# A change to a kernel

A Trainium2 kernel in raw Bass. Each change is traced through the code before it is run; then its result is given, and at the end why.

## The inputs

From the reference program:

~~~python
kernel_name = 'mk_xattn_seq_d2_seqx_r4_d86a6b'
~~~

The reference program's inputs, by name, type and shape:

~~~text
x: float32 [16, 512, 256]
ctx_1024: float32 [16, 64, 256]
itok_BxS_0_255: int32 [16, 512]
L0_xattn_gamma_q: float32 [256]
L0_xattn_gamma_kv: float32 [256]
L0_xattn_Wq: float32 [256, 256]
L0_xattn_Wk: float32 [256, 256]
L0_xattn_Wv: float32 [256, 256]
L0_xattn_Wo: float32 [256, 256]
L1_xattn_Wq: float32 [256, 256]
L1_xattn_bq: float32 [256]
L1_xattn_Wk: float32 [256, 256]
L1_xattn_bk: float32 [256]
L1_xattn_Wv: float32 [256, 256]
L1_xattn_bv: float32 [256]
L1_xattn_Wf: float32 [256, 256]
L1_xattn_bf: float32 [256]
L1_xattn_ln_gamma: float32 [256]
L1_xattn_ln_beta: float32 [256]
~~~

## The kernel

This version passes the check below. Parts that the changes do not touch are left out, as marked.

~~~python
import concourse.bass as bass
from concourse import mybir
from contextlib import ExitStack
B, T, D, K, H = 16, 512, 256, 64, 16
HD = D // H
P = 128
DC = D // P
TT = T // P
PAIRS = H // 2
HPH = H // DC
EPS_RMS = 1.1920929e-07
EPS_DEN = 1e-06
LN_EPS = 1e-05
CT = B * K // P
RING = 4
C_ID, C_HEAD, C_HALF, C_DEN, C_POS, C_END = 0, 128, 136, 138, 234, 236
def xattn_pair(nc: bass.Bass, xT, ctx, ctxT, idx, gq, gkv, wq0T, wk0T, wv0T, wo0T,
               wq1, bq1, wk1, bk1, wv1, bv1, wf1, bf1, ln_g, ln_b, consts, out):
    f32 = mybir.dt.float32
    f32r = mybir.dt.float32r
    i32 = mybir.dt.int32
    ALU = mybir.AluOpType
    ACT = mybir.ActivationFunctionType
    AX = mybir.AxisListType
    es = ExitStack()
    with es:
        def sb(name, shape, dt=f32):
            return es.enter_context(nc.sbuf_tensor(name, shape, dt))
        def sem(name):
            return es.enter_context(nc.semaphore(name))
        cst = sb("cst", [P, C_END])
        ident = cst[:, C_ID:C_ID + P]
        head_mask = cst[:, C_HEAD:C_HEAD + HPH]
        half_mask = cst[:, C_HALF:C_HALF + 2]
        den_sel = cst[:, C_DEN:C_DEN + 96].rearrange("p (s c) -> p s c", s=3)
# ... lines 36 to 44 left out
        x_ring = sb("x_ring", [P, RING, DC, T])
# ... lines 46 to 49 left out
        w_hi = {n: sb("wh_" + n, [P, DC, D], f32r) for n in ("q0", "o0", "q1")}
        w_lo = {n: sb("wl_" + n, [P, DC, D], f32r) for n in ("q0", "o0", "q1")}
        k0_hi = sb("k0_hi", [P, DC, B * K], f32r)
        k0_lo = sb("k0_lo", [P, DC, B * K], f32r)
        kb_hi = sb("kb_hi", [P, DC, HPH * K], f32r)
        kb_lo = sb("kb_lo", [P, DC, HPH * K], f32r)
# ... lines 56 to 60 left out
        x_hi = sb("x_hi", [P, DC, T], f32r)
        x_lo = sb("x_lo", [P, DC, T], f32r)
        q0_hi = sb("q0_hi", [P, DC, T], f32r)
        q0_lo = sb("q0_lo", [P, DC, T], f32r)
        w = sb("w", [P, PAIRS, T])
        den_sb = sb("den_sb", [P, T])
# ... lines 67 to 69 left out
        o_hi = sb("o_hi", [P, DC, T], f32r)
        o_lo = sb("o_lo", [P, DC, T], f32r)
        xp_hi = sb("xp_hi", [P, DC, T], f32r)
        xp_lo = sb("xp_lo", [P, DC, T], f32r)
# ... lines 74 to 88 left out
        xsq, rep_sb, oT, _, xpT, q1T, _, _ = (bufs[:, n, :].rearrange("p (c t) -> p c t", c=DC) for n in range(8))
# ... lines 90 to 102 left out
        ps = es.enter_context(nc.psum_tensor("ps", [P, 8, 512], f32))
# ... lines 104 to 111 left out
        above_ready, mask_ready, xsq_ready, xh_ready, xl_ready = map(sem, (
            "above_ready", "mask_ready", "xsq_ready", "xh_ready", "xl_ready"))
        q0_mm, q0h_ready, q0l_ready, s_mm, relu_done, w_ready = map(sem, (
            "q0_mm", "q0h_ready", "q0l_ready", "s_mm", "relu_done", "w_ready"))
        den_mm, num_mm, den_cp, denT_mm, dmin_ready, dcl_ready, rden_ready = map(sem, (
            "den_mm", "num_mm", "den_cp", "denT_mm", "dmin_ready", "dcl_ready", "rden_ready"))
        rexp_ready, rep_mm, rep_cp, o_ready, oh_ready, ol_ready = map(sem, (
            "rexp_ready", "rep_mm", "rep_cp", "o_ready", "oh_ready", "ol_ready"))
        xp_mm, xp_ready, xph_ready, xpl_ready, q1_mm, q1_ready, sc_mm = map(sem, (
            "xp_mm", "xp_ready", "xph_ready", "xpl_ready", "q1_mm", "q1_ready", "sc_mm"))
        smax_ready, sdiff_ready, ex_ready, ssum_ready, rsum_ready, enf_ready, enh_ready, en_ready = map(sem, (
            "smax_ready", "sdiff_ready", "ex_ready", "ssum_ready", "rsum_ready", "enf_ready", "enh_ready", "en_ready"))
        eT_mm, eT_ready, z_mm = map(sem, ("eT_mm", "eT_ready", "z_mm"))
# ... lines 125 to 128 left out
        FIRST_STEADY, LAST_STEADY = 2, B - 1
        def steps(engine, step):
            step(0, None, None)
            step(1, 0, None)
            with engine.Fori(FIRST_STEADY, LAST_STEADY) as i:
                step(i, i - 1, i - 2)
            step(B - 1, B - 2, B - 3, last=True)
            step(None, B - 1, B - 2)
            step(None, None, B - 1)
        def first(n):
            return isinstance(n, int) and n == 0
        def f32_view(t):
            return t.bitcast(f32)
        RESULTS = ["act"] * 4 + ["act"] * 4 + ["dve"] * 4 + ["act"] * CT + ["dve"] * CT
        K1, V1, K0, V0, VF = 0, 4, 8, 12, 12 + CT
        def copied_until(n, engine):
            return sum(e == engine for e in RESULTS[:n + 1])
        @block.sync
        def _(sp):
            def weight(name, src, done):
                sp.dma_start(raw[name], src.rearrange("(c p) e -> p c e", p=P)).then_inc(done, 16)
            def load(i):
                sp.dma_start(x_ring[:, i % RING, :, :], xT[i].rearrange("(c p) t -> p c t", p=P)).then_inc(x_in, 16)
                sp.dma_start(idx_ring[:, i % RING, :], idx[i].partition_broadcast(P)).then_inc(idx_in, 16)
            for i, v in enumerate((gq, gkv, bq1, bk1, bv1)):
                sp.dma_start(vec[:, i, :], v).then_inc(consts_in, 16)
            sp.dma_start(cst[:, :], consts).then_inc(consts_in, 16)
            weight("k1", wk1, wk1_in)
            sp.dma_start(ctxT_sb, ctxT.rearrange("(c p) n -> p c n", p=P)).then_inc(ctxT_in, 16)
            sp.dma_start(ctx_sb, ctx.rearrange("(t p) d -> p t d", p=P)).then_inc(ctx_in, 16)
            weight("v1", wv1, wv1_in)
            weight("k0", wk0T, w0_in)
# ... lines 161 to 166 left out
            for t, v in ((bf_row, bf1), (lng_row, ln_g), (lnb_row, ln_b)):
                sp.dma_start(t[:, :], v.partition_broadcast(P)).then_inc(w1_in, 16)
            sp.wait_ge(prep_act, copied_until(VF - 1, "act"))
            for half in range(2):
                for odd in range(2):
                    sp.dma_start(v0d[half * K:(half + 1) * K, odd::2, :], v0n[odd * K:(odd + 1) * K, :, :]).then_inc(v0d_in, 16)
            sp.wait_ge(x_in, 16)
            sp.wait_ge(idx_in, 16)
            load(1)
            sp.wait_ge(prep_dve, copied_until(VF + CT - 1, "dve"))
            sp.wait_ge(weights_ready, 3)
            for half in range(2):
                for odd in range(2):
                    sp.dma_start(vfd[half * K:(half + 1) * K, odd::2, :], vfn[odd * K:(odd + 1) * K, :, :]).then_inc(vfd_in, 16)
            for i in range(2, RING):
                sp.wait_ge(x_in, 16 * i)
                sp.wait_ge(idx_in, 16 * i)
                load(i)
            with sp.Fori(1, B - RING + 1) as read:
                sp.wait_ge(mask_ready, read)
                sp.wait_ge(xp_ready, read)
                sp.wait_ge(x_in, 16 * read + 16 * (RING - 1))
                sp.wait_ge(idx_in, 16 * read + 16 * (RING - 1))
                load(read + (RING - 1))
        @block.gpsimd
        def _(pool):
            G = nc.gpsimd
# ... lines 194 to 196 left out
            G.memset(k1T[:, :, B * K:], 0.0).then_inc(k1_padded, 1)
            pool.wait_ge(cms_done, CT)
            G.tensor_scalar(cmean[:, :], cms[:, :], 1.0 / D, EPS_RMS, ALU.mult, ALU.add).then_inc(cmean_done, 1)
            pool.wait_ge(cmean_done, 1)
            pool.wait_ge(half_set, 3)
            G.tensor_tensor(crs[:, :], cmean[:, :], minus_half[:, :], ALU.pow).then_inc(crs_done, 1)
            def build_kblk(f):
                for table, blk in ((k0_hi, kb_hi), (k0_lo, kb_lo)):
                    for g in range(DC):
                        i = G.tensor_tensor(blk[:, g, :].rearrange("p (h k) -> p h k", k=K),
                                            f32_view(table[:, g, bass.ts(f, K)]).unsqueeze(1).broadcast_to([P, HPH, K]),
                                            head_mask.unsqueeze(2).broadcast_to([P, HPH, K]), ALU.mult)
                i.then_inc(kblk_ready, 1)
            def build_vblk(f):
                G.tensor_tensor(vblk[:, :, :].rearrange("p c (j d) -> p c j d", j=2),
                                v0d[:, f, :].rearrange("p (c j d) -> p c j d", j=2, d=HD),
                                half_mask.unsqueeze(1).unsqueeze(3).broadcast_to([P, PAIRS, 2, HD]),
                                ALU.mult).then_inc(vblk_ready, 1)
            def split_x_lo(f):
                pool.wait_ge(xh_ready, f + 1)
                G.tensor_tensor(x_lo[:, :, :], x_ring[:, f % RING, :, :], f32_view(x_hi[:, :, :]), ALU.subtract).then_inc(xl_ready, 1)
            pool.wait_ge(consts_in, 16 * 6)
            split_x_lo(0)
            pool.wait_ge(prep_dve, copied_until(V0 - 1, "dve"))
            build_kblk(0)
            pool.wait_ge(v0d_in, 16 * 4)
            build_vblk(0)
            def step(f, b, n, last=False):
                if n is not None:
                    pool.wait_ge(var_ready, n + 1)
                    G.tensor_tensor(veps[:, :], var[:, :], ln_eps[:, :], ALU.add).then_inc(veps_ready, 1)
                    pool.wait_ge(veps_ready, n + 1)
                    G.tensor_tensor(rstd[:, :], veps[:, :], minus_half[:, 0:TT], ALU.pow).then_inc(rstd_ready, 1)
                    pool.wait_ge(rstd_ready, n + 1)
                    pool.wait_ge(nmean_ready, n + 1)
                    G.tensor_tensor(nbias[:, :], nmean[:, :], rstd[:, :], ALU.mult).then_inc(nbias_ready, 1)
                if f is not None and not last:
                    split_x_lo(f + 1)
                if n is not None:
                    pool.wait_ge(zn_ready, n + 1)
                    if not first(n):
                        pool.wait_ge(out_done, 16 * n)
                    G.tensor_tensor(zo, zn, lng_row[:, :].unsqueeze(1).broadcast_to([P, TT, D]), ALU.mult).then_inc(zg_ready, 1)
                    pool.wait_ge(zg_ready, n + 1)
                    G.tensor_tensor(zo, zo, lnb_row[:, :].unsqueeze(1).broadcast_to([P, TT, D]), ALU.add).then_inc(zo_ready, 1)
                    pool.wait_ge(zo_ready, n + 1)
                    pool.dma_start(out[n].rearrange("(j p) d -> p j d", p=P), zo).then_inc(out_done, 16)
                if f is not None and not last:
                    pool.wait_ge(s_mm, 4 * f + 4)
                    build_kblk(f + 1)
                    pool.wait_ge(num_mm, f + 1)
                    build_vblk(f + 1)
                if f is not None:
                    if b is not None:
                        pool.wait_ge(z_mm, b + 1)
                    else:
                        pool.wait_ge(vfd_in, 16 * 4)
                    G.tensor_tensor(vf_hi[:, :], vfd[:, f, :], zeros[:, :], ALU.add).then_inc(vfh_ready, 1)
            steps(pool, step)
            pool.wait_ge(out_done, 16 * B)
        @block.tensor
        def _(pe):
            mm = nc.tensor.matmul
            def result(n, parts):
                if n >= 4:
                    owner = RESULTS[n - 4]
                    pe.wait_ge(prep_act if owner == "act" else prep_dve, copied_until(n - 4, owner))
                for i, (stationary, moving, cols) in enumerate(parts):
                    last = mm(ps[:, 4 + n % 4, 0:cols], stationary, moving, start=(i == 0), stop=(i == len(parts) - 1))
                last.then_inc(prep_mm, 1)
            def transposed(n0, name, src):
                for e in range(DC):
                    for n in range(2):
                        result(n0 + 2 * e + n, [(raw[name][:, c, e * P:(e + 1) * P], src[:, c, n * 512:(n + 1) * 512], 512)
                                                for c in range(DC)])
# ... lines 272 to 277 left out
            for t in range(CT):
# ... lines 279 to 281 left out
                for c in range(DC):
                    last = nc.tensor.transpose(ps[:, t % 4, c * P:(c + 1) * P], kn[:, t, c * P:(c + 1) * P], ident)
                last.then_inc(knT_mm, 1)
            pe.wait_ge(knT_cp, CT)
            pe.wait_ge(folded, 3)
# ... lines 287 to 289 left out
            pe.wait_ge(w1_in, 16 * 6)
            pe.wait_ge(prep_act, copied_until(K0 - 1, "act"))
            for t in range(CT):
                result(VF + t, [(v1T[:, c, t * P:(t + 1) * P], raw["f1"][:, c, :], D) for c in range(DC)])
            pe.wait_ge(prep_dve, copied_until(VF + CT - 1, "dve"))
            pe.wait_ge(weights_ready, 3)
            pe.wait_ge(k1_padded, 1)
            def split_product(o, hi, lo, m_hi, m_lo, chunks):
                for n, c in enumerate(chunks):
                    mm(o, hi(c), m_hi(c), start=(n == 0), stop=False)
                    mm(o, hi(c), m_lo(c), start=False, stop=False)
                    last = mm(o, lo(c), m_hi(c), start=False, stop=(n == len(chunks) - 1))
                return last
            def project(bank0, name, m_hi, m_lo, done):
                for e in range(DC):
                    last = split_product(ps[:, bank0 + e, :],
                                         lambda c: w_hi[name][:, c, e * P:(e + 1) * P],
                                         lambda c: w_lo[name][:, c, e * P:(e + 1) * P],
                                         lambda c: m_hi[:, c, :], lambda c: m_lo[:, c, :], range(DC))
                last.then_inc(done, 1)
            def scores(f, b, pairs):
                for c in pairs:
                    if c == 2 and b is not None:
                        pe.wait_ge(xp_ready, b + 1)
                    if c >= 4 and c % 2 == 0:
                        pe.wait_ge(relu_done, 4 * f + (c - 4) // 2 + 1)
                    cols = slice((c % 4) * P, (c % 4 + 1) * P)
                    last = split_product(ps[:, c % 4, :], lambda g: kb_hi[:, g, cols], lambda g: kb_lo[:, g, cols],
                                         lambda g: q0_hi[:, g, :], lambda g: q0_lo[:, g, :], [c // 4])
                    if c % 2:
                        last.then_inc(s_mm, 1)
            def step(f, b, n, last=False):
                if f is not None:
                    pe.wait_ge(xh_ready, f + 1)
                    pe.wait_ge(xl_ready, f + 1)
                    project(0, "q0", x_hi, x_lo, q0_mm)
                if b is not None:
                    pe.wait_ge(oh_ready, 2 * b + 2)
                    pe.wait_ge(ol_ready, 2 * b + 2)
                    project(2, "o0", o_hi, o_lo, xp_mm)
                if f is not None:
                    pe.wait_ge(q0h_ready, f + 1)
                    pe.wait_ge(q0l_ready, f + 1)
                    pe.wait_ge(kblk_ready, f + 1)
                    scores(f, b, range(0, 4))
                    scores(f, b, range(4, PAIRS))
                if b is not None:
                    pe.wait_ge(xph_ready, b + 1)
                    pe.wait_ge(xpl_ready, b + 1)
                    if not first(b):
                        pe.wait_ge(zn_ready, b)
                    project(6, "q1", xp_hi, xp_lo, q1_mm)
                def numerators(g):
                    for q in range(4):
                        i = mm(ps[32 * q:32 * q + 32, 4 + g, :], vblk[:, 4 * g + q, :], w[:, 4 * g + q, :],
                               start=True, stop=True)
                    return i
                def denominators(g):
                    for q in range(4):
                        i = mm(ps[32 * q:32 * q + 32, 6, :], den_sel[:, g, :], w[:, 4 * g + q, :],
                               start=(g == 0), stop=(g == DC - 1 and q > 0))
                    return i
                if f is not None:
                    pe.wait_ge(vblk_ready, f + 1)
                    if b is not None:
                        pe.wait_ge(o_ready, 2 * b + 2)
                    pe.wait_ge(w_ready, 4 * f + 2)
                    numerators(0)
                if b is not None:
                    pe.wait_ge(q1_ready, b + 1)
                if f is not None:
                    denominators(0)
                if b is not None:
                    for j in range(TT):
                        for c in range(DC):
                            i = mm(ps[:, 7, j * P:(j + 1) * P], q1T[:, c, j * P:(j + 1) * P],
                                   k1T[:, c, bass.ds(b * K, 2 * K)], start=(c == 0), stop=(c == DC - 1))
                    i.then_inc(sc_mm, 1)
                if f is not None:
                    pe.wait_ge(w_ready, 4 * f + 4)
                    denominators(1)
                    pe.wait_ge(xsq_ready, f + 1)
                    for c in range(DC):
                        i = mm(ps[0:32, 6, :], den_sel[:, 2, :], xsq[:, c, :], start=False, stop=(c == DC - 1))
                    i.then_inc(den_mm, 1)
                    numerators(1).then_inc(num_mm, 1)
                    pe.wait_ge(den_cp, f + 1)
                    for j in range(TT):
                        i = nc.tensor.transpose(ps[:, 6, j * P:(j + 1) * P], den_sb[:, j * P:(j + 1) * P], ident)
                    i.then_inc(denT_mm, 1)
                if b is not None:
                    pe.wait_ge(en_ready, b + 1)
                    for j in range(TT):
                        i = nc.tensor.transpose(ps[:, 7, j * P:(j + 1) * P],
                                                f32_view(en[:, j, :, :]).rearrange("p a k -> p (a k)"), ident)
                    i.then_inc(eT_mm, 1)
                    if f is not None:
                        pe.wait_ge(dcl_ready, f + 1)
                    for j in range(TT):
                        if j == 2:
                            pe.wait_ge(eT_ready, b + 1)
                        for c in range(DC):
                            at = (j % 2) * D + c * P
                            mm(ps[:, 6 + j // 2, at:at + P], xpT[:, c, j * P:(j + 1) * P], ident,
                               is_transpose=True, start=(at == 0), stop=False, skip_group_check=True)
                if f is not None:
                    pe.wait_ge(rexp_ready, f + 1)
                    for g in range(DC):
                        for j in range(TT):
                            i = nc.tensor.transpose(ps[:, 2 + g, j * P:(j + 1) * P], rexp[:, j, g * P:(g + 1) * P], ident)
                        i.then_inc(rep_mm, 1)
                if b is not None:
# ... lines 402 to 410 left out
        def _(act):
            A = nc.scalar.activation
            act.wait_ge(consts_in, 16 * 6)
            act.wait_ge(ctx_in, 16)
            for t in range(CT):
                if t:
                    act.wait_ge(cms_done, t)
                A(csq, ctx_sb[:, t, :], ACT.Square, accum_out=cms[:, t:t + 1]).then_inc(cms_done, 1)
            def copy_out(n, dst, cols, func, **kw):
                act.wait_ge(prep_mm, n + 1)
                return A(dst, ps[:, 4 + n % 4, 0:cols], func, **kw)
            for n0, dst, bias in ((K1, k1T, 3), (V1, v1T, 4)):
# ... lines 423 to 426 left out
            for t in range(CT):
                act.wait_ge(knT_mm, t + 1)
                A(knT[:, :, t * P:(t + 1) * P], ps[:, t % 4, 0:D].rearrange("p (c n) -> p c n", c=DC), ACT.Copy).then_inc(knT_cp, 1)
            for e in range(DC):
                for h in range(2):
                    copy_out(K0 + 2 * e + h, k0_hi[:, e, h * 512:(h + 1) * 512], 512, ACT.Copy).then_inc(k0h_cp, 1)
            for t in range(CT):
                copy_out(V0 + t, v0n[:, t, :], D, ACT.Copy).then_inc(prep_act, 1)
            def split_x_hi(f):
                act.wait_ge(x_in, 16 * f + 16)
                if not first(f):
                    act.wait_ge(q0_mm, f)
                A(x_hi[:, :, :], x_ring[:, f % RING, :, :], ACT.Copy).then_inc(xh_ready, 1)
            def square(f, k):
                act.wait_ge(relu_done, 4 * f + k + 1)
                A(w[:, 2 * k:2 * k + 2, :], w[:, 2 * k:2 * k + 2, :], ACT.Square).then_inc(w_ready, 1)
            split_x_hi(0)
            def step(f, b, n, last=False):
                if f is not None:
                    act.wait_ge(q0_mm, f + 1)
                    A(q0_hi[:, :, :], ps[:, 0:2, :], ACT.Copy).then_inc(q0h_ready, 1)
                    if not last:
                        split_x_hi(f + 1)
                    if not first(f):
                        act.wait_ge(den_mm, f)
                    A(xsq, x_ring[:, f % RING, :, :], ACT.Square).then_inc(xsq_ready, 1)
                if n is not None:
                    act.wait_ge(z_mm, n + 1)
                    act.wait_ge(nbias_ready, n + 1)
                    if not first(n):
                        act.wait_ge(zg_ready, n)
                    for j in range(TT):
                        i = A(zn[:, j, :], ps[:, 6 + j // 2, (j % 2) * D:(j % 2 + 1) * D], ACT.Identity,
                              bias=nbias[:, j:j + 1], scale=rstd[:, j:j + 1])
                    i.then_inc(zn_ready, 1)
                if b is not None:
                    act.wait_ge(xp_ready, b + 1)
                    A(xp_hi[:, :, :], xpT, ACT.Copy).then_inc(xph_ready, 1)
                if f is not None:
                    for k in range(4):
                        square(f, k)
                if b is not None:
                    act.wait_ge(q1_mm, b + 1)
                    for e in range(DC):
                        i = A(q1T[:, e, :], ps[:, 6 + e, :], ACT.Gelu, bias=vec[:, 2, e:e + 1])
                    i.then_inc(q1_ready, 1)
                    act.wait_ge(sdiff_ready, b + 1)
                    A(ex[:, :, :], sdiff[:, :, :], ACT.Exp).then_inc(ex_ready, 1)
                if f is not None:
                    act.wait_ge(den_mm, f + 1)
                    A(den_sb[:, :], ps[:, 6, :], ACT.Copy).then_inc(den_cp, 1)
                if b is not None:
                    act.wait_ge(eT_mm, b + 1)
                    A(eT[:, :], ps[:, 7, :], ACT.Copy).then_inc(eT_ready, 1)
                if f is not None:
                    for g in range(DC):
                        act.wait_ge(rep_mm, 2 * f + g + 1)
                        A(rep_sb[:, g, :], ps[:, 2 + g, :], ACT.Copy).then_inc(rep_cp, 1)
                    for g in range(DC):
                        act.wait_ge(o_ready, 2 * f + g + 1)
                        A(o_hi[:, g, :], oT[:, g, :], ACT.Copy).then_inc(oh_ready, 1)
            steps(act, step)
        @block.vector
        def _(dve):
            V = nc.vector
            dve.wait_ge(consts_in, 16 * 6)
            dve.wait_ge(w0_in, 16 * 3)
            for n, g in (("k0", 1), ("v0", 1), ("q0", 0)):
                for c in range(DC):
                    last = V.tensor_scalar(raw[n][:, c, :], raw[n][:, c, :], vec[:, g, c:c + 1], None, ALU.mult)
                last.then_inc(folded, 1)
            dve.wait_ge(crs_done, 1)
            for t in range(CT):
# ... lines 500 to 502 left out
            for i, n in enumerate(("q0", "o0", "q1")):
                V.tensor_copy(w_hi[n][:, :, :], raw[n]).then_inc(weights_hi, 1)
                dve.wait_ge(weights_hi, i + 1)
                V.tensor_tensor(w_lo[n][:, :, :], raw[n], f32_view(w_hi[n][:, :, :]), ALU.subtract).then_inc(weights_ready, 1)
            for e in range(DC):
                for h in range(2):
                    dve.wait_ge(k0h_cp, 2 * e + h + 1)
                    V.tensor_tensor(k0_lo[:, e, h * 512:(h + 1) * 512], ps[:, 4 + (K0 + 2 * e + h) % 4, :],
                                    f32_view(k0_hi[:, e, h * 512:(h + 1) * 512]), ALU.subtract).then_inc(prep_dve, 1)
            for t in range(CT):
                dve.wait_ge(prep_mm, VF + t + 1)
                V.tensor_tensor(vfn[:, t, :], ps[:, 4 + (VF + t) % 4, 0:D], bf_row[:, :], ALU.add).then_inc(prep_dve, 1)
            def build_mask(f):
                dve.wait_ge(idx_in, 16 * f + 16)
                V.tensor_scalar(above[:, :], idx_ring[:, f % RING, :], pos, -1.0, ALU.subtract, ALU.is_ge).then_inc(above_ready, 1)
                dve.wait_ge(above_ready, f + 1)
                V.scalar_tensor_tensor(mask[:, :], idx_ring[:, f % RING, :], pos1, above[:, :], ALU.is_le, ALU.mult).then_inc(mask_ready, 1)
            build_mask(0)
            def relu_mask(f, k):
                dve.wait_ge(s_mm, 4 * f + k + 1)
                V.scalar_tensor_tensor(w[:, 2 * k:2 * k + 2, :], ps[:, 2 * (k % 2):2 * (k % 2) + 2, :], 0.0,
                                       mask[:, :].unsqueeze(1).broadcast_to([P, 2, T]), ALU.max, ALU.mult).then_inc(relu_done, 1)
            def step(f, b, n, last=False):
                if f is not None:
                    dve.wait_ge(q0h_ready, f + 1)
                    V.tensor_tensor(q0_lo[:, :, :], ps[:, 0:2, :], f32_view(q0_hi[:, :, :]), ALU.subtract).then_inc(q0l_ready, 1)
                if b is not None:
                    dve.wait_ge(xp_mm, b + 1)
                    V.tensor_tensor(xpT, ps[:, 2:4, :], x_ring[:, b % RING, :, :], ALU.add).then_inc(xp_ready, 1)
                if f is not None:
                    dve.wait_ge(mask_ready, f + 1)
                    if not first(f):
                        dve.wait_ge(num_mm, f)
                    relu_mask(f, 0)
                    relu_mask(f, 1)
                if b is not None:
                    dve.wait_ge(vfh_ready, b + 1)
                    V.tensor_tensor(vf_lo[:, :], vfd[:, b, :], f32_view(vf_hi[:, :]), ALU.subtract).then_inc(vf_ready, 1)
                    dve.wait_ge(xph_ready, b + 1)
                    V.tensor_tensor(xp_lo[:, :, :], xpT, f32_view(xp_hi[:, :, :]), ALU.subtract).then_inc(xpl_ready, 1)
                if f is not None:
                    relu_mask(f, 2)
                    relu_mask(f, 3)
                    if not last:
                        build_mask(f + 1)
                if b is not None:
                    dve.wait_ge(sc_mm, b + 1)
                    sc = ps[:, 7, :].rearrange("p (j n) -> p j n", n=P)[:, :, 0:K]
                    def per_row(t):
                        return t[:, :].unsqueeze(2).broadcast_to([P, TT, K])
                    V.tensor_reduce(smax[:, :], sc, AX.X, ALU.max).then_inc(smax_ready, 1)
                    dve.wait_ge(smax_ready, b + 1)
                    V.tensor_tensor(sdiff[:, :, :], sc, per_row(smax), ALU.subtract).then_inc(sdiff_ready, 1)
                    dve.wait_ge(ex_ready, b + 1)
                    V.tensor_reduce(ssum[:, :], ex[:, :, :], AX.X, ALU.add).then_inc(ssum_ready, 1)
                    dve.wait_ge(ssum_ready, b + 1)
                    V.reciprocal(rsum[:, :], ssum[:, :]).then_inc(rsum_ready, 1)
                    dve.wait_ge(rsum_ready, b + 1)
                    V.tensor_tensor(enf[:, :, :], ex[:, :, :], per_row(rsum), ALU.mult).then_inc(enf_ready, 1)
                    dve.wait_ge(enf_ready, b + 1)
                    V.tensor_copy(en[:, :, 0, :], enf[:, :, :]).then_inc(enh_ready, 1)
                    dve.wait_ge(enh_ready, b + 1)
                    V.tensor_tensor(en[:, :, 1, :], enf[:, :, :], f32_view(en[:, :, 0, :]), ALU.subtract).then_inc(en_ready, 1)
                if f is not None:
                    dve.wait_ge(denT_mm, f + 1)
                    dT = ps[:, 6, :].rearrange("p (j q r) -> p j q r", j=TT, q=4)
                    V.tensor_scalar(dmin[:, :], dT[:, :, 0, 4], 16.0 * EPS_DEN / D, 16.0 * EPS_DEN * EPS_RMS,
                                    ALU.mult, ALU.add).then_inc(dmin_ready, 1)
                    dve.wait_ge(dmin_ready, f + 1)
                    for g in range(DC):
                        i = V.tensor_tensor(dcl[:, :, HPH * g:HPH * (g + 1)].rearrange("p j (q i) -> p j q i", i=2),
                                            dT[:, :, :, 2 * g:2 * g + 2],
                                            dmin[:, :].unsqueeze(2).unsqueeze(3).broadcast_to([P, TT, 4, 2]), ALU.max)
                    i.then_inc(dcl_ready, 1)
                    dve.wait_ge(dcl_ready, f + 1)
                    V.reciprocal(rden[:, :, :], dcl[:, :, :]).then_inc(rden_ready, 1)
                    dve.wait_ge(rden_ready, f + 1)
# ... lines 580 to 585 left out
                    for g in range(DC):
                        dve.wait_ge(oh_ready, 2 * f + g + 1)
                        V.tensor_tensor(o_lo[:, g, :], oT[:, g, :], f32_view(o_hi[:, g, :]), ALU.subtract).then_inc(ol_ready, 1)
                if b is not None:
                    dve.wait_ge(z_mm, b + 1)
# ... lines 591 to 595 left out
                    V.tensor_tensor(mean_gap[:, :], mean_e, mean_o, ALU.subtract)
                    V.scalar_tensor_tensor(nmean2[:, :], mean_e, -1.0, mean_o, ALU.mult, ALU.subtract)
                    V.tensor_tensor(m2_sum[:, :], m2_e, m2_o, ALU.add).then_inc(parts_ready, 1)
                    dve.wait_ge(parts_ready, b + 1)
                    V.scalar_tensor_tensor(gap_sq[:, :], mean_gap[:, :], 0.25, mean_gap[:, :], ALU.mult, ALU.mult).then_inc(gap_ready, 1)
                    V.tensor_scalar(nmean[:, :], nmean2[:, :], 0.5, None, ALU.mult).then_inc(nmean_ready, 1)
                    dve.wait_ge(gap_ready, b + 1)
                    V.scalar_tensor_tensor(var[:, :], m2_sum[:, :], 1.0 / D, gap_sq[:, :], ALU.mult, ALU.add).then_inc(var_ready, 1)
            steps(dve, step)
def shape_constants():
    import numpy as np
    c = np.zeros((P, C_END), np.float32)
    r = np.arange(P)
    c[r, C_ID + r] = 1.0
    c[r, C_HEAD + r // HD] = 1.0
    c[r, C_HALF + r // K] = 1.0
    for s in range(2):
        c[r, C_DEN + 32 * s + 2 * s + r // K] = 1.0
    c[:, C_DEN + 64 + 4] = 1.0
    c[:, C_POS] = r % K
    c[:, C_POS + 1] = r % K + 1
    return c
def kernel(**inputs):
# ... lines 619 to 622 left out
    def by_partition(v):
        return np.ascontiguousarray(v.reshape(DC, P).T)
# ... lines 625 to 638 left out
    args = [nc.dram_tensor(k, v.shape, mybir.dt.from_np(v.dtype), kind="ExternalInput").ap() for k, v in arrays.items()]
    args.append(nc.dram_tensor("out", (B, T, D), mybir.dt.float32, kind="ExternalOutput").ap())
# ... lines 641 to 644 left out
~~~

## The check

Each version is built for the chip and then run in the instruction-level simulator with its race detector on. The run must end, and the outputs must be finite and agree with the reference within bounds. A version can fail by a data race, a semaphore race, a deadlock, NaN or inf, wrong values, a read of memory that it has not written, or a refusal by the build. The simulator fills memory that was never written with NaN and refuses most reads of bytes that still belong to an earlier tile. The race detector takes semaphore waits and drains, with what follows from them, as order. Queue order serves between TensorE's matmuls and transposes, except in the row-tile case below; on another engine it does not order a compute instruction's write after an earlier compute instruction's read, whatever the distance. It also counts as data races, when nothing orders them, two engines on one PSUM bank and 32-partition quadrant, reads included; two matmuls from different row tiles of one tiling mode into one bank and quadrant; and two Pool instructions in which different Q7 cores both read or both write the same 16 partitions, the cores being counted from each operand's start partition. A wait on an engine's compute instruction covers its earlier compute instructions. Most reads of SBUF or PSUM bytes last written under another tensor's name are refused, padding included.

## Change 1, to the kernel above

~~~diff
--- before.py
+++ after.py
@@ -135,6 +135,18 @@
             step(B - 1, B - 2, B - 3, last=True)
             step(None, B - 1, B - 2)
             step(None, None, B - 1)
+        def steps_turned(engine, head, tail):
+            head(0, None)
+            tail(0, None)
+            head(1, 0)
+            tail(1, 0)
+            head(FIRST_STEADY, FIRST_STEADY - 1)
+            with engine.Fori(FIRST_STEADY, LAST_STEADY) as i:
+                tail(i, i - 1)
+                head(i + 1, i)
+            tail(B - 1, B - 2, last=True)
+            head(None, B - 1)
+            tail(None, B - 1)
         def first(n):
             return isinstance(n, int) and n == 0
         def f32_view(t):
@@ -183,8 +195,8 @@
                 sp.wait_ge(idx_in, 16 * i)
                 load(i)
             with sp.Fori(1, B - RING + 1) as read:
+                sp.wait_ge(xp_ready, 2 * read)
                 sp.wait_ge(mask_ready, read)
-                sp.wait_ge(xp_ready, read)
                 sp.wait_ge(x_in, 16 * read + 16 * (RING - 1))
                 sp.wait_ge(idx_in, 16 * read + 16 * (RING - 1))
                 load(read + (RING - 1))
@@ -213,8 +225,8 @@
                                 half_mask.unsqueeze(1).unsqueeze(3).broadcast_to([P, PAIRS, 2, HD]),
                                 ALU.mult).then_inc(vblk_ready, 1)
             def split_x_lo(f):
-                pool.wait_ge(xh_ready, f + 1)
-                G.tensor_tensor(x_lo[:, :, :], x_ring[:, f % RING, :, :], f32_view(x_hi[:, :, :]), ALU.subtract).then_inc(xl_ready, 1)
+                pool.wait_ge(xh_ready, 2 * f + 2)
+                G.tensor_tensor(x_lo[:, :, :], x_ring[:, f % RING, :, :], f32_view(x_hi[:, :, :]), ALU.subtract).then_inc(xl_ready, 2)
             pool.wait_ge(consts_in, 16 * 6)
             split_x_lo(0)
             pool.wait_ge(prep_dve, copied_until(V0 - 1, "dve"))
@@ -294,51 +306,46 @@
             pe.wait_ge(prep_dve, copied_until(VF + CT - 1, "dve"))
             pe.wait_ge(weights_ready, 3)
             pe.wait_ge(k1_padded, 1)
-            def split_product(o, hi, lo, m_hi, m_lo, chunks):
-                for n, c in enumerate(chunks):
-                    mm(o, hi(c), m_hi(c), start=(n == 0), stop=False)
-                    mm(o, hi(c), m_lo(c), start=False, stop=False)
-                    last = mm(o, lo(c), m_hi(c), start=False, stop=(n == len(chunks) - 1))
-                return last
-            def project(bank0, name, m_hi, m_lo, done):
-                for e in range(DC):
-                    last = split_product(ps[:, bank0 + e, :],
-                                         lambda c: w_hi[name][:, c, e * P:(e + 1) * P],
-                                         lambda c: w_lo[name][:, c, e * P:(e + 1) * P],
-                                         lambda c: m_hi[:, c, :], lambda c: m_lo[:, c, :], range(DC))
-                last.then_inc(done, 1)
+            def project(bank0, name, m_hi, m_lo, ready_hi, ready_lo, i, done):
+                for c in range(DC):
+                    pe.wait_ge(ready_hi, 2 * i + c + 1)
+                    pe.wait_ge(ready_lo, 2 * i + c + 1)
+                    for e in range(DC):
+                        o = ps[:, bank0 + e, :]
+                        hi, lo = (t[name][:, c, e * P:(e + 1) * P] for t in (w_hi, w_lo))
+                        mm(o, hi, m_hi[:, c, :], start=(c == 0), stop=False)
+                        mm(o, lo, m_hi[:, c, :], start=False, stop=False)
+                        last = mm(o, hi, m_lo[:, c, :], start=False, stop=(c == DC - 1))
+                        if c == DC - 1:
+                            last.then_inc(done, 1)
             def scores(f, b, pairs):
                 for c in pairs:
+                    if c == 0 or c == HPH // 2:
+                        pe.wait_ge(q0h_ready, 2 * f + c // 4 + 1)
+                        pe.wait_ge(q0l_ready, 2 * f + c // 4 + 1)
                     if c == 2 and b is not None:
-                        pe.wait_ge(xp_ready, b + 1)
+                        pe.wait_ge(xp_ready, 2 * b + 2)
                     if c >= 4 and c % 2 == 0:
                         pe.wait_ge(relu_done, 4 * f + (c - 4) // 2 + 1)
                     cols = slice((c % 4) * P, (c % 4 + 1) * P)
-                    last = split_product(ps[:, c % 4, :], lambda g: kb_hi[:, g, cols], lambda g: kb_lo[:, g, cols],
-                                         lambda g: q0_hi[:, g, :], lambda g: q0_lo[:, g, :], [c // 4])
+                    o, g = ps[:, c % 4, :], c // 4
+                    mm(o, kb_hi[:, g, cols], q0_hi[:, g, :], start=True, stop=False)
+                    mm(o, kb_lo[:, g, cols], q0_hi[:, g, :], start=False, stop=False)
+                    last = mm(o, kb_hi[:, g, cols], q0_lo[:, g, :], start=False, stop=True)
                     if c % 2:
                         last.then_inc(s_mm, 1)
             def step(f, b, n, last=False):
                 if f is not None:
-                    pe.wait_ge(xh_ready, f + 1)
-                    pe.wait_ge(xl_ready, f + 1)
-                    project(0, "q0", x_hi, x_lo, q0_mm)
-                if b is not None:
-                    pe.wait_ge(oh_ready, 2 * b + 2)
-                    pe.wait_ge(ol_ready, 2 * b + 2)
-                    project(2, "o0", o_hi, o_lo, xp_mm)
-                if f is not None:
-                    pe.wait_ge(q0h_ready, f + 1)
-                    pe.wait_ge(q0l_ready, f + 1)
+                    project(0, "q0", x_hi, x_lo, xh_ready, xl_ready, f, q0_mm)
+                if b is not None:
+                    project(2, "o0", o_hi, o_lo, oh_ready, ol_ready, b, xp_mm)
+                if f is not None:
                     pe.wait_ge(kblk_ready, f + 1)
-                    scores(f, b, range(0, 4))
-                    scores(f, b, range(4, PAIRS))
-                if b is not None:
-                    pe.wait_ge(xph_ready, b + 1)
-                    pe.wait_ge(xpl_ready, b + 1)
+                    scores(f, b, range(PAIRS))
+                if b is not None:
                     if not first(b):
                         pe.wait_ge(zn_ready, b)
-                    project(6, "q1", xp_hi, xp_lo, q1_mm)
+                    project(6, "q1", xp_hi, xp_lo, xph_ready, xpl_ready, b, q1_mm)
                 def numerators(g):
                     for q in range(4):
                         i = mm(ps[32 * q:32 * q + 32, 4 + g, :], vblk[:, 4 * g + q, :], w[:, 4 * g + q, :],
@@ -346,7 +353,7 @@
                     return i
                 def denominators(g):
                     for q in range(4):
-                        i = mm(ps[32 * q:32 * q + 32, 6, :], den_sel[:, g, :], w[:, 4 * g + q, :],
+                        i = mm(ps[32 * q:32 * q + 32, 0, :], den_sel[:, g, :], w[:, 4 * g + q, :],
                                start=(g == 0), stop=(g == DC - 1 and q > 0))
                     return i
                 if f is not None:
@@ -355,11 +362,10 @@
                         pe.wait_ge(o_ready, 2 * b + 2)
                     pe.wait_ge(w_ready, 4 * f + 2)
                     numerators(0)
+                    pe.wait_ge(relu_done, 4 * f + 3)
+                    denominators(0)
                 if b is not None:
                     pe.wait_ge(q1_ready, b + 1)
-                if f is not None:
-                    denominators(0)
-                if b is not None:
                     for j in range(TT):
                         for c in range(DC):
                             i = mm(ps[:, 7, j * P:(j + 1) * P], q1T[:, c, j * P:(j + 1) * P],
@@ -370,28 +376,29 @@
                     denominators(1)
                     pe.wait_ge(xsq_ready, f + 1)
                     for c in range(DC):
-                        i = mm(ps[0:32, 6, :], den_sel[:, 2, :], xsq[:, c, :], start=False, stop=(c == DC - 1))
+                        i = mm(ps[0:32, 0, :], den_sel[:, 2, :], xsq[:, c, :], start=False, stop=(c == DC - 1))
                     i.then_inc(den_mm, 1)
                     numerators(1).then_inc(num_mm, 1)
                     pe.wait_ge(den_cp, f + 1)
                     for j in range(TT):
-                        i = nc.tensor.transpose(ps[:, 6, j * P:(j + 1) * P], den_sb[:, j * P:(j + 1) * P], ident)
+                        i = nc.tensor.transpose(ps[:, 0, j * P:(j + 1) * P], den_sb[:, j * P:(j + 1) * P], ident)
                     i.then_inc(denT_mm, 1)
-                if b is not None:
+                def back(j):
+                    for c in range(DC):
+                        at = (j % 2) * D + c * P
+                        mm(ps[:, 6 + j // 2, at:at + P], xpT[:, c, j * P:(j + 1) * P], ident,
+                           is_transpose=True, start=(at == 0), stop=False, skip_group_check=True)
+                if b is not None:
+                    back(0)
+                    back(1)
                     pe.wait_ge(en_ready, b + 1)
                     for j in range(TT):
                         i = nc.tensor.transpose(ps[:, 7, j * P:(j + 1) * P],
                                                 f32_view(en[:, j, :, :]).rearrange("p a k -> p (a k)"), ident)
                     i.then_inc(eT_mm, 1)
-                    if f is not None:
-                        pe.wait_ge(dcl_ready, f + 1)
-                    for j in range(TT):
-                        if j == 2:
-                            pe.wait_ge(eT_ready, b + 1)
-                        for c in range(DC):
-                            at = (j % 2) * D + c * P
-                            mm(ps[:, 6 + j // 2, at:at + P], xpT[:, c, j * P:(j + 1) * P], ident,
-                               is_transpose=True, start=(at == 0), stop=False, skip_group_check=True)
+                    pe.wait_ge(eT_ready, b + 1)
+                    back(2)
+                    back(3)
                 if f is not None:
                     pe.wait_ge(rexp_ready, f + 1)
                     for g in range(DC):
@@ -435,16 +442,17 @@
             def split_x_hi(f):
                 act.wait_ge(x_in, 16 * f + 16)
                 if not first(f):
-                    act.wait_ge(q0_mm, f)
-                A(x_hi[:, :, :], x_ring[:, f % RING, :, :], ACT.Copy).then_inc(xh_ready, 1)
+                    act.wait_ge(q0_mm, 2 * f)
+                A(x_hi[:, :, :], x_ring[:, f % RING, :, :], ACT.Copy).then_inc(xh_ready, 2)
             def square(f, k):
                 act.wait_ge(relu_done, 4 * f + k + 1)
                 A(w[:, 2 * k:2 * k + 2, :], w[:, 2 * k:2 * k + 2, :], ACT.Square).then_inc(w_ready, 1)
             split_x_hi(0)
             def step(f, b, n, last=False):
                 if f is not None:
-                    act.wait_ge(q0_mm, f + 1)
-                    A(q0_hi[:, :, :], ps[:, 0:2, :], ACT.Copy).then_inc(q0h_ready, 1)
+                    for g in range(DC):
+                        act.wait_ge(q0_mm, 2 * f + g + 1)
+                        A(q0_hi[:, g, :], ps[:, g, :], ACT.Copy).then_inc(q0h_ready, 1)
                     if not last:
                         split_x_hi(f + 1)
                     if not first(f):
@@ -460,21 +468,26 @@
                               bias=nbias[:, j:j + 1], scale=rstd[:, j:j + 1])
                     i.then_inc(zn_ready, 1)
                 if b is not None:
-                    act.wait_ge(xp_ready, b + 1)
-                    A(xp_hi[:, :, :], xpT, ACT.Copy).then_inc(xph_ready, 1)
-                if f is not None:
-                    for k in range(4):
-                        square(f, k)
-                if b is not None:
-                    act.wait_ge(q1_mm, b + 1)
+                    for g in range(DC):
+                        act.wait_ge(xp_ready, 2 * b + g + 1)
+                        A(xp_hi[:, g, :], xpT[:, g, :], ACT.Copy).then_inc(xph_ready, 1)
+                if f is not None:
+                    square(f, 0)
+                    square(f, 1)
+                if b is not None:
                     for e in range(DC):
+                        act.wait_ge(q1_mm, 2 * b + e + 1)
                         i = A(q1T[:, e, :], ps[:, 6 + e, :], ACT.Gelu, bias=vec[:, 2, e:e + 1])
                     i.then_inc(q1_ready, 1)
+                if f is not None:
+                    square(f, 2)
+                    square(f, 3)
+                if b is not None:
                     act.wait_ge(sdiff_ready, b + 1)
                     A(ex[:, :, :], sdiff[:, :, :], ACT.Exp).then_inc(ex_ready, 1)
                 if f is not None:
                     act.wait_ge(den_mm, f + 1)
-                    A(den_sb[:, :], ps[:, 6, :], ACT.Copy).then_inc(den_cp, 1)
+                    A(den_sb[:, :], ps[:, 0, :], ACT.Copy).then_inc(den_cp, 1)
                 if b is not None:
                     act.wait_ge(eT_mm, b + 1)
                     A(eT[:, :], ps[:, 7, :], ACT.Copy).then_inc(eT_ready, 1)
@@ -522,13 +535,15 @@
                 dve.wait_ge(s_mm, 4 * f + k + 1)
                 V.scalar_tensor_tensor(w[:, 2 * k:2 * k + 2, :], ps[:, 2 * (k % 2):2 * (k % 2) + 2, :], 0.0,
                                        mask[:, :].unsqueeze(1).broadcast_to([P, 2, T]), ALU.max, ALU.mult).then_inc(relu_done, 1)
-            def step(f, b, n, last=False):
-                if f is not None:
-                    dve.wait_ge(q0h_ready, f + 1)
-                    V.tensor_tensor(q0_lo[:, :, :], ps[:, 0:2, :], f32_view(q0_hi[:, :, :]), ALU.subtract).then_inc(q0l_ready, 1)
-                if b is not None:
-                    dve.wait_ge(xp_mm, b + 1)
-                    V.tensor_tensor(xpT, ps[:, 2:4, :], x_ring[:, b % RING, :, :], ALU.add).then_inc(xp_ready, 1)
+            def head(f, b):
+                if f is not None:
+                    for g in range(DC):
+                        dve.wait_ge(q0h_ready, 2 * f + g + 1)
+                        V.tensor_tensor(q0_lo[:, g, :], ps[:, g, :], f32_view(q0_hi[:, g, :]), ALU.subtract).then_inc(q0l_ready, 1)
+                if b is not None:
+                    for g in range(DC):
+                        dve.wait_ge(xp_mm, 2 * b + g + 1)
+                        V.tensor_tensor(xpT[:, g, :], ps[:, 2 + g, :], x_ring[:, b % RING, g, :], ALU.add).then_inc(xp_ready, 1)
                 if f is not None:
                     dve.wait_ge(mask_ready, f + 1)
                     if not first(f):
@@ -538,13 +553,15 @@
                 if b is not None:
                     dve.wait_ge(vfh_ready, b + 1)
                     V.tensor_tensor(vf_lo[:, :], vfd[:, b, :], f32_view(vf_hi[:, :]), ALU.subtract).then_inc(vf_ready, 1)
-                    dve.wait_ge(xph_ready, b + 1)
-                    V.tensor_tensor(xp_lo[:, :, :], xpT, f32_view(xp_hi[:, :, :]), ALU.subtract).then_inc(xpl_ready, 1)
+                    for g in range(DC):
+                        dve.wait_ge(xph_ready, 2 * b + g + 1)
+                        V.tensor_tensor(xp_lo[:, g, :], xpT[:, g, :], f32_view(xp_hi[:, g, :]), ALU.subtract).then_inc(xpl_ready, 1)
                 if f is not None:
                     relu_mask(f, 2)
                     relu_mask(f, 3)
-                    if not last:
-                        build_mask(f + 1)
+            def tail(f, b, last=False):
+                if f is not None and not last:
+                    build_mask(f + 1)
                 if b is not None:
                     dve.wait_ge(sc_mm, b + 1)
                     sc = ps[:, 7, :].rearrange("p (j n) -> p j n", n=P)[:, :, 0:K]
@@ -565,7 +582,7 @@
                     V.tensor_tensor(en[:, :, 1, :], enf[:, :, :], f32_view(en[:, :, 0, :]), ALU.subtract).then_inc(en_ready, 1)
                 if f is not None:
                     dve.wait_ge(denT_mm, f + 1)
-                    dT = ps[:, 6, :].rearrange("p (j q r) -> p j q r", j=TT, q=4)
+                    dT = ps[:, 0, :].rearrange("p (j q r) -> p j q r", j=TT, q=4)
                     V.tensor_scalar(dmin[:, :], dT[:, :, 0, 4], 16.0 * EPS_DEN / D, 16.0 * EPS_DEN * EPS_RMS,
                                     ALU.mult, ALU.add).then_inc(dmin_ready, 1)
                     dve.wait_ge(dmin_ready, f + 1)
@@ -601,7 +618,7 @@
                     V.tensor_scalar(nmean[:, :], nmean2[:, :], 0.5, None, ALU.mult).then_inc(nmean_ready, 1)
                     dve.wait_ge(gap_ready, b + 1)
                     V.scalar_tensor_tensor(var[:, :], m2_sum[:, :], 1.0 / D, gap_sq[:, :], ALU.mult, ALU.add).then_inc(var_ready, 1)
-            steps(dve, step)
+            steps_turned(dve, head, tail)
 def shape_constants():
     import numpy as np
     c = np.zeros((P, C_END), np.float32)
~~~

### Trace

1. The hunks in order.
 - `steps_turned`: a new driver for vector only, `head(f, b)` and `tail(f, b, last)`.
 - SP loop: `xp_ready` now at `2 * read`, before `mask_ready`.
 - Pool `split_x_lo`: waits `xh_ready` at 2f+2 and increments `xl_ready` by 2.
 - PE `project`: chunk loop outermost, waits per chunk, one `done` per output bank (0/1, 2/3, 6/7).
 - PE `scores`: `q0h_ready`/`q0l_ready` waits moved inside, per half; banks `c % 4`.
 - PE `step`: waits removed; `denominators` and the denominator transposes move from bank 6 to bank 0; a `relu_done` wait is added; `back(j)` for banks 6/7 is hoisted, without the `dcl_ready` wait.
 - ACT: `x_hi` increments by 2; `q0_hi`, `xp_hi` and Gelu go per chunk; squares 2 and 3 come after Gelu; `den_sb` reads bank 0.
 - DVE: `q0_lo`, `xpT` and `xp_lo` go per chunk; `dT` reads bank 0; the step is cut into `head` and `tail`.

2. Does `steps_turned` visit the same work? The old order was step(0), step(1,0), steps 2 to 14, step(15,14,last), step(None,15), step(None,None,15). The new one gives head/tail 0, head/tail 1, head(2,1), then tail(i,i-1) and head(i+1,i) for i = 2..14, ending with head(15,14), then tail(15,14,last), head(None,15), tail(None,15). DVE used no `n` in its old step. The sequence is the same, and `build_mask(i+1)` stops at 15.

3. Do the doubled counts agree? `xh_ready` and `xl_ready` rise by 2 per f, so after f=0 both are 2, and `project` waits 1 then 2; at f=7 it waits 15 and 16 and the values reach 16. `q0_mm` rises once per e: 2f+1 and 2f+2. `split_x_hi(f)` waits `q0_mm` at 2f, covering both banks of f-1. `xp_ready` rises by 2 per b; SP waits `2 * read`, so read=1 needs b=0 complete. PE waits `xp_ready` at 2b+2. `oh_ready` and `ol_ready` were already two per step. All counts agree.

4. `project` accumulation: are two open groups clearing each other's bits? For `q0`, e=0 is in bank 0 and e=1 in bank 1, each with `start=(c == 0)` on its first matmul. By the Trainium skill's PSUM page, a first matmul clears bits only in its own bank, so they are independent. The first done comes on bank 0's sixth matmul, while bank 1's last three follow; ACT then reads bank 0 only.

5. `project(2, "o0")` at c=0 writes banks 2 and 3 after only `oh_ready` 2b+1. Bank 3's last reader is ACT's `rep_sb[:, 1, :]` copy, which precedes `o_hi[:, 0, :]` on ACT. A wait on an engine's compute instruction covers its earlier compute instructions, so bank 3 is free.

6. Bank 0 for the denominators: who touched it last? Scores c=4 writes it, and `relu_mask(f, 2)` reads banks 0 and 1. PE now has `pe.wait_ge(relu_done, 4 * f + 3)` before `denominators(0)`, which covers k=2. `den_sb` is copied after `den_mm`, transposes follow `den_cp`, and DVE reads `dT` after `denT_mm`. The next `project(0, ...)` comes after PE's `rexp_ready` wait, itself after DVE's `dcl`. Closed by that wait.

7. Scores and the `q0` banks. In `scores`:
 `if c == 0 or c == HPH // 2:` with HPH = 16 // 2 = 8, so the waits happen at c=0 and c=4. At c=0 the values are `q0h_ready` 2f+1 and `q0l_ready` 2f+1; at c=4 they are 2f+2.
 Output banks are c=0 to bank 0, c=1 to bank 1, c=2 to bank 2, c=3 to bank 3.
 Readers of bank 1: ACT `A(q0_hi[:, 1, :], ps[:, 1, :], ...)`, giving `q0h_ready` 2f+2, and DVE `V.tensor_tensor(q0_lo[:, 1, :], ps[:, 1, :], ...)`, giving `q0l_ready` 2f+2.

8. Does anything order the c=1 matmul after those reads? Trip f=0: `project` issues, PE waits `kblk_ready` 1 (Pool, from `prep_dve` data, not dependent on q0), then `q0h_ready` 1 and `q0l_ready` 1. DVE's `q0_lo[:, 0, :]` satisfies the latter. PE runs three matmuls into bank 0 and goes straight to `mm(ps[:, 1, :], ..., start=True)`. At that point DVE has only to have finished g=0; its g=1 read of bank 1 may be pending or running, and ACT's g=1 copy too, since `q0h_ready` 1 covers only g=0.

9. Trip f=7, b=6: the extra PE waits are `oh_ready`/`ol_ready` at 13 and 14, raised in the producers' previous step, before q0 of f=7. `kblk_ready` 8 depends on `s_mm` 28, the previous step. The `xp_ready` 14 wait would cover the DVE g=1 read, as DVE adds xpT after both `q0_lo`, but it sits at c=2, after c=1. In the last trip, f=15, b=14, the same holds. The removed lines waited on `q0h_ready` and `q0l_ready` for the whole two-bank copy before any score; that order is gone for bank 1.

10. The overwrite also concerns values: if c=1 wins, `q0_hi[:, 1, :]` or `q0_lo[:, 1, :]` would take scores in place of the projection. Independently, PE writing bank 1 beside an ACT or DVE read is the bank collision of the skill's PSUM page.

11. Remaining places. Could the reordering deadlock? ACT does xp_hi, squares 0 and 1, Gelu (needs q1, issued before numerators), squares 2 and 3. PE needs `w_ready` 4f+2, then `relu_done` 4f+3, then `q1_ready`, then `w_ready` 4f+4. DVE's relu 2 needs `xph_ready` and scores only. No cycle appears.
 `back(0)` and `back(1)` write bank 6 after the `q1_ready` wait, so Gelu has read it; the denominators no longer use bank 6. `back(2)` follows `eT_ready`, which frees bank 7. Lines left out in `step` after `rexp_ready` do not bear on bank 1.

12. Weighing: step 8 leaves the score write to bank 1 unordered against the ACT and DVE reads of that bank from f=0 on, with no transitive wait. That is a missing edge on every schedule, met in the first steady use of `scores`, before any output could be compared. The counters and the other bank moves hold. The forecast is a data race on PSUM bank 1.

Verdict before the run: it fails with a data race (chance of passing: 4 in 100).

### Result

The version failed with a data race.

~~~text
PsumBankConflict: PSUM bank conflict (core 0): PE WRITE(ps) and the earlier Activation READ(ps) both use PSUM bank 1, partitions 0-31, and nothing orders them: the earlier instruction is Activation instruction #39 and engine PE is only synchronized with Activation instructions through #38.
Prior Instruction I-1162 : ACT Activation wait:S[q0_mm]>=2 out=[dt.float32r@q0_hi_set+512:[[1024, 128], [1, 512]]] in=[dt.float32@ps_set+512:[[4096, 128], [1, 512]], 0, 1, 0] func=ActivationFunctionType.Copy  update:S[q0h_ready]++1
Current Instruction I-458 :  PE Matmult out=[dt.float32@ps_set+512:[[4096, 128], [1, 512]]] in=[dt.float32r@q0_hi_set:[[1024, 128], [1, 512]], dt.float32r@kb_hi_set+128:[[1024, 128], [1, 128]]] start_tensor_calc=True stop_tensor_calc=False tile_size=(128, 128) tile_position=(0, 0) 
~~~

## Trying a fix

Step 8 already found this: PE's I-458 is the c=1 start matmul into bank 1, and Activation instruction #39, I-1162, is the g=1 copy behind `q0_mm` 2. `q0h_ready` 1 synchronizes PE only through #38. The c=1 matmul needs both q0 counts at 2f+2.

~~~diff
--- before.py
+++ after.py
@@ -321,7 +321,7 @@
             def scores(f, b, pairs):
                 for c in pairs:
-                    if c == 0 or c == HPH // 2:
-                        pe.wait_ge(q0h_ready, 2 * f + c // 4 + 1)
-                        pe.wait_ge(q0l_ready, 2 * f + c // 4 + 1)
+                    if c < 2:
+                        pe.wait_ge(q0h_ready, 2 * f + c + 1)
+                        pe.wait_ge(q0l_ready, 2 * f + c + 1)
                     if c == 2 and b is not None:
                         pe.wait_ge(xp_ready, 2 * b + 2)
~~~

The c=0 matmul still starts on the first half. At c=1 both counts reach 2f+2, so the ACT and DVE reads of bank 1 are finished, and the pairs from c=4 on inherit that order for their operands. Both producers need only `q0_mm`, already issued, so no cycle arises. The moves to bank 0 and the hoisted `back` calls look closed by printed waits; a second hidden fault in left-out lines is the remaining risk. Chance of passing: 88 in 100.

The patched version passed the check.

The run confirms that the wait at c=1 cures the bank 1 fault for the check (no run on a chip). Scores at c=0 may still start on the first half, and nothing sound is given up. In the forecast, "Both producers need only `q0_mm`" is false: DVE's subtract waits on ACT's copy, `dve.wait_ge(q0h_ready, 2 * f + g + 1)`. Its view of bank 0 rests partly on the left-out lines that raise `rexp_ready`.

## Why change 1 failed

The rule that decides the case: a matmul that overwrites a bank has to be ordered after the earlier readers of that bank in the quadrants that it writes, whichever operand chunk it takes. The race detector counts by PSUM bank and quadrant. Before the change, one `q0h_ready` and one `q0l_ready` wait covered both banks.

A chip could be harmed: the Trainium skill's PSUM page gives mostly wrong data for reads colliding with a TensorE write, and an early score would replace the projection (not run).

The trace in hindsight. The forecast was right. Steps 7 and 8 decided it, and they hold. The message confirms the ACT side; it does not show the DVE side of step 8, which the patch orders as well.

False: step 12, "met in the first steady use of `scores`": by step 12's own "from f=0 on" it is the first call, in the peeled `step(0, None, None)`, before the loop; the message's `S[q0_mm]>=2` is f=0.

Also false: step 11, "DVE's relu 2 needs `xph_ready` and scores only": in DVE's queue it also stands behind `dve.wait_ge(vfh_ready, b + 1)`, a count that Pool raises in its previous step, so no cycle comes of it.

False in a detail: step 5, "after only `oh_ready` 2b+1": `project` also waits `pe.wait_ge(ready_lo, 2 * i + c + 1)`, here `ol_ready` 2b+1, before those matmuls; its conclusion on bank 3 stands. Step 1 has `back(j)` hoisted for banks 6/7, but only `back(0)` and `back(1)`, which write bank 6, move ahead of the `en_ready` wait; `back(2)` and `back(3)` still follow `eT_ready`.

The conclusions on counts, bank 0 and deadlock in steps 3, 6 and 11 are borne out for the check by the patched version, which keeps those lines. Step 6 leaned on `rexp_ready` following `dcl`; the lines that raise `rexp_ready` are left out. The trace named no second fault, and the run showed none.

To carry over. When a whole-tensor wait is split per chunk, check every PSUM bank the next writer reuses against the readers of that bank, not only the chunk that the writer takes as its operand.
